# A change to a kernel

A Trainium2 kernel in raw Bass. Each change is traced through the code before it is run; then its result is given, and at the end why.

## The inputs

The reference program's inputs, by name, type and shape:

~~~text
x: float32 [16, 512, 1024]
ctx_2048: float32 [16, 512, 1024]
L0_xattn_ssm_kernel: float32 [64, 1024]
L0_xattn_D: float32 [64]
L0_ffn_router_w: float32 [1024, 32]
L0_ffn_router_bias: float32 [32]
L0_ffn_w_gate: float32 [32, 1024, 512]
L0_ffn_w_up: float32 [32, 1024, 512]
L0_ffn_w_down: float32 [32, 512, 1024]
L0_ffn_sw_gate: float32 [1024, 1024]
L0_ffn_sw_up: float32 [1024, 1024]
L0_ffn_sw_down: float32 [1024, 1024]
~~~

## The kernel

This version passes the check below. Parts that the changes do not touch are left out, as marked.

~~~python
import concourse.bass as bass
from concourse import mybir
from contextlib import ExitStack
F32 = mybir.dt.float32
F32R = mybir.dt.float32r
I32 = mybir.dt.int32
ALU = mybir.AluOpType
ACT = mybir.ActivationFunctionType
AXX = mybir.AxisListType.X
P = 128
B, CH, L = 16, 512, 1024
HD = 8
HEADS = CH // HD
PAIRS = HD * (HD + 1) // 2
LB = L // P
LAGS = HD // 2
XC = HD + LAGS - 1
# ... lines 18 to 24 stand in the diff
EPS = 1e-5
E, EG, GSZ, TKG, K = 32, 8, 4, 4, 8
I, SI = 512, 1024
SCALE = 2.5
RB = 8
LIST = NTOK
LROWS = LIST // P
EXPERT_TILES = NTOK * K // P + E
SH0 = EXPERT_TILES
SH1 = SH0 + NTILE
TILES = SH1 + NTILE
TCOLS = -(-TILES // P)
NE = E + SI // I
GU, DN = 4, 2
UNITS = GU + DN
C_ID, C_TRI, C_ONE = 0, 128, 256
# ... lines 41 to 46 left out
F_EXPERT, F_FIRST, F_ROW = range(3)
# ... lines 48 to 65 left out
        self.sem, self.n = sem, 0
# ... lines 67 to 73 left out
class Step:
    def __init__(self, block, u):
        self.block, self.u = block, u
    def n(self, k):
        return 8 * self.block + (self.u - k)
    def half(self, k):
        return 4 * self.block + (self.u - k) // 2
    def slot(self, k):
        return (self.u - k) % 2
    def on(self, k):
        return not isinstance(self.block, int) or 0 <= self.n(k) < 64
    def past(self, k):
        return self.n(k) if not isinstance(self.block, int) else min(max(self.n(k), 0), 64)
NORM, INS, KVS, CONV, TAIL, OUT, ROUTE = 0, 1, 1, 2, 3, 3, 4
LOOPED = (2, 8)
BLOCKS = 9
STEPS = 68
def walk(eng, step, chain=None):
    for block in range(LOOPED[0]):
        for u in range(8):
            step(Step(block, u))
    with eng.Fori(0, LOOPED[1] - LOOPED[0]) as turn:
        block = turn + LOOPED[0]
        if chain:
            chain.restart(eng)
        for u in range(8):
            step(Step(block, u))
    if chain:
        chain.restart(eng)
    for block in range(LOOPED[1], BLOCKS):
        for u in range(8):
            if 8 * block + u < STEPS:
                step(Step(block, u))
def wait(eng, sem, value):
    if not isinstance(value, int) or value > 0:
        eng.wait_ge(sem, value)
def settle(pool, turns):
    pool.sem_inc(turns, 1)
def list_tile(pool, lists, toki, place, t, listed):
    for k in range(K):
# ... lines 114 to 116 left out
def load_weights(sp, raw, w_ld, gate, up, down, before_unit):
# ... lines 118 to 123 left out
    for q in range(DN):
        before_unit(GU + q)
        sp.dma_start(raw[:, L // P + 2 * q:L // P + 2 * q + 2, :],
# ... lines 127 to 131 left out
def head_rows(t, head):
    v = t.rearrange("b (h c) l -> h c b l", c=HD)
    return v[bass.ds(head, 1)].rearrange("o c b l -> (o c) b l")
def mix_and_route(nc, A, keep):
# ... lines 136 to 138 left out
    with es:
        def sb(name, shape, dt=F32):
            return es.enter_context(nc.sbuf_tensor(name, shape, dt))
        def sem(name):
            return es.enter_context(nc.semaphore(name))
        kT = [sb(f"kT{i}", [P, LB, XC * B]) for i in range(2)]
        qT = [sb(f"qT{i}", [P, LB, XC * B]) for i in range(2)]
        kv = [sb(f"kv{i}", [P, 2, COLS]) for i in range(2)]
        khi = [sb(f"khi{i}", [P, LB, COLS], F32R) for i in range(2)]
# ... lines 148 to 156 stand in the diff
        rws = sb("rws", [P, LB, E])
        biasb = sb("biasb", [P, E])
        junk = sb("junk", [P, L])
        mv_in = sb("mv_in", [P, 2])
        sd_in = sb("sd_in", [P, 3])
        mv_out = sb("mv_out", [P, 2])
        sd_out = sb("sd_out", [P, 3])
        lg = sb("lg", [P, RB, E])
# ... lines 165 to 169 left out
        wn = sb("wn", [P, RB, E])
        key = sb("key", [P, RB, E])
        runs = sb("runs", [P, RB + 1, E])
# ... lines 173 to 191 stand in the diff
            return bass.AP(tensor=v.tensor, offset=v.offset, ap=[list(v.ap[0])] + dims)
        yps = [es.enter_context(nc.psum_tensor(f"yps{i}", [P, 2, 512], F32)) for i in range(2)]
        y4 = es.enter_context(nc.psum_tensor("y4", [P, LB, HALF], F32))
        ps = es.enter_context(nc.psum_tensor("ps", [P, 2 * 512], F32))
        pss = es.enter_context(nc.psum_tensor("pss", [P, 512], F32))
# ... lines 197 to 203 stand in the diff
        mean_out, var_out, sqrt_out = sem("mean_out"), sem("var_out"), sem("sqrt_out")
        scale_in, normed, scale_out, normed2 = (sem("scale_in"), sem("normed"), sem("scale_out"),
                                                sem("normed2"))
        kv_built, kv_high, kv_low = sem("kv_built"), sem("kv_high"), sem("kv_low")
        xin_mm, q_copied = sem("xin_mm"), sem("q_copied")
        y_mm, y4_mm, y_used, y4_used = sem("y_mm"), sem("y4_mm"), sem("y_used"), sem("y4_used")
        reduced = sem("reduced")
        out_mm, out_added = sem("out_mm"), sem("out_added")
        x2T_mm, x2T_copied = sem("x2T_mm"), sem("x2T_copied")
        lg_mm, lg_copied, scored = sem("lg_mm"), sem("lg_copied"), sem("scored")
        chose, rank_mm, rank_used = sem("chose"), sem("rank_mm"), sem("rank_used")
        placed, listed, place_free = sem("placed"), sem("listed"), sem("place_free")
        dve_seq, pool_turns = sem("dve_seq"), sem("pool_turns")
        block = es.enter_context(nc.Block())
        @block.sync
        def _(sp):
            sp.dma_start(kp[:, P - 1:P - 1 + L], kern).then_inc(setup_ld, 16)
            sp.dma_start(sd_in[0:HEADS, 0:1], dvec.rearrange("(h o) -> h o", o=1)).then_inc(setup_ld, 16)
# ... lines 222 to 226 left out
            sp.dma_start(lists[0:E * LIST, :].rearrange("(p n) o -> p (n o)", p=P), zero_i)\
# ... lines 228 to 231 left out
            sp.dma_start(kph, kp_hi.bitcast(F32)).then_inc(kpad_st, 16)
            sp.wait_ge(kp_low, 1)
            sp.dma_start(kpl, kp_lo.bitcast(F32)).then_inc(kpad_st, 16)
# ... lines 235 to 240 stand in the diff
                        sp.wait_ge(kpad_st, 32)
                    wait(sp, y_mm, GROUPS * (n - 1))
                    sp.dma_start(thi[i][:, :].bitcast(F32), kernel_blocks(kph, n)).then_inc(t_ld[i], 16)
                    sp.dma_start(tlo[i][:, :].bitcast(F32), kernel_blocks(kpl, n)).then_inc(t_ld[i], 16)
                if s.on(NORM):
                    n, i = s.n(NORM), s.slot(NORM)
                    wait(sp, kv_built, GROUPS * (n - 1))
                    sp.dma_start(kT[i][:, :, :], ctx[bass.ds(n, 1)].rearrange("o p m c -> (o p) m c"))\
                        .then_inc(k_ld[i], 16)
# ... lines 250 to 258 stand in the diff
                    sp.dma_start(xnd[bass.ds(s.n(OUT) * P, P), :], xn2[s.slot(OUT)][:, :])\
                        .then_inc(xn_st[s.slot(OUT)], 16)
            walk(sp, step)
            sp.wait_ge(x2_st, 16 * NTILE)
            for i in range(2):
                sp.wait_ge(xn_st[i], 16 * NTILE // 2)
        @block.gpsimd
        def _(pool):
            def pair_products(s, q):
# ... lines 268 to 270 left out
                if q == 0:
                    pool.wait_ge(k_ld[s.slot(KVS)], 16 * (s.half(KVS) + 1))
                wait(pool, kv_low, GROUPS * n + q - 1)
                row = XC * B
                pool.tensor_tensor(kv[q % 2][:, :, 0:MAIN].rearrange("p r (d c) -> p r d c", d=LAGS),
                                   view(kk, 2 * q, 0, [[row, 2], [0, LAGS], [1, P]]),
                                   view(kk, 2 * q, 0, [[row, 2], [B, LAGS], [1, P]]), ALU.mult)
                pool.tensor_tensor(kv[q % 2][:, :, MAIN:COLS],
                                   kk[:, 2 * q:2 * q + 2, 0:HALF], kk[:, 2 * q:2 * q + 2, HALF:2 * HALF],
                                   ALU.mult).then_inc(kv_built, 1)
            def kv_lower(s, q):
# ... lines 282 to 284 left out
                pool.wait_ge(kv_high, GROUPS * n + q + 1)
                pool.tensor_tensor(klo[i][:, 2 * q:2 * q + 2, :], kv[q % 2][:, :, :],
                                   khi[i][:, 2 * q:2 * q + 2, :].bitcast(F32), ALU.subtract).then_inc(kv_low, 1)
            def step(s):
                pair_products(s, 0)
                pair_products(s, 1)
                kv_lower(s, 0)
                pair_products(s, 2)
                kv_lower(s, 1)
# ... lines 294 to 303 stand in the diff
                for t in tiles:
                    list_tile(pool, lists, toki, place, t, listed)
                if RB - 1 in tiles:
                    pool.wait_ge(listed, 16 * RB * K * (r + 1))
                    pool.sem_inc(place_free, 1)
            pool.sem_inc(place_free, 1)
# ... lines 310 to 316 stand in the diff
                if not s.on(KVS):
                    return
                n, i = s.n(KVS), s.slot(KVS)
                act.wait_ge(kv_built, GROUPS * n + q + 1)
                wait(act, y_mm, GROUPS * (n - 1))
                act.activation(khi[i][:, 2 * q:2 * q + 2, :], kv[q % 2][:, :, :], ACT.Copy).then_inc(kv_high, 1)
# ... lines 323 to 329 stand in the diff
            def statistics(src, mv, sd, n, mean, var, root):
                act.activation(junk[:, :], src[:, :], ACT.Copy, scale=-1.0 / L, accum_out=mv[:, 0:1]).then_inc(mean, 1)
                act.wait_ge(mean, n + 1)
                act.activation(junk[:, :], src[:, :], ACT.Square, bias=mv[:, 0:1], accum_out=mv[:, 1:2])\
                    .then_inc(var, 1)
                act.wait_ge(var, n + 1)
                act.activation(sd[:, 0:1], mv[:, 1:2], ACT.Sqrt, scale=1.0 / L,
                               bias=con[:, C_EPS:C_EPS + 1]).then_inc(root, 1)
            def step(s):
                kv_higher(s, 0)
                if s.on(INS):
                    copy_queries(s)
# ... lines 342 to 354 stand in the diff
                    n = s.n(OUT)
                    act.wait_ge(out_added, n + 1)
# ... lines 357 to 375 stand in the diff
            act.wait_ge(kp_ready, 1)
            act.activation(kp_hi, kp, ACT.Copy).then_inc(kp_high, 1)
            act.wait_ge(setup_ld, 80)
            act.wait_ge(kpad_st, 32)
            walk(act, step)
        @block.vector
        def _(dve):
# ... lines 383 to 385 left out
            def scale_and_shift(sd, mv):
                link(dve.reciprocal(sd[:, 1:2], sd[:, 0:1]))
                return dve.tensor_tensor(sd[:, 2:3], mv[:, 0:1], sd[:, 1:2], ALU.mult)
# ... lines 389 to 457 stand in the diff
                two = sb_[:, :, :].rearrange("p t (g a c) -> p (t g) a c", a=2, c=2)
                dve.tensor_tensor(pm[:, :, 0:2], two[:, :, :, 0], two[:, :, :, 1], ALU.max)
                link(dve.tensor_tensor(pm[:, :, 2:4], two[:, :, :, 0], two[:, :, :, 1], ALU.min))
                g = gs[:, :, :].rearrange("p t g -> p (t g)")
                gb = gsel[:, :, :].rearrange("p t g -> p (t g)")
                dve.tensor_tensor(g, pm[:, :, 0], pm[:, :, 1], ALU.max)
                dve.tensor_tensor(gb, pm[:, :, 0], pm[:, :, 1], ALU.min)
                link(dve.tensor_tensor(pm[:, :, 2], pm[:, :, 2], pm[:, :, 3], ALU.max))
                link(dve.tensor_tensor(gb, gb, pm[:, :, 2], ALU.max))
                link(dve.tensor_tensor(g, g, gb, ALU.add))
                other = gs[:, :, :].rearrange("p t (o g) -> p t o g", o=1).to_broadcast([P, RB, EG, EG])
                own = gs[:, :, :].rearrange("p t (g o) -> p t g o", o=1).to_broadcast([P, RB, EG, EG])
                dve.tensor_tensor(cmp8[:, 0], other, own, ALU.is_gt)
                link(dve.tensor_tensor(cmp8[:, 1], other, own, ALU.is_equal))
                before = con[:, C_GT:C_GT + EG * EG].rearrange("p (o g h) -> p o g h", o=1, g=EG)\
                    .to_broadcast([P, RB, EG, EG])
                link(dve.tensor_tensor(cmp8[:, 1], cmp8[:, 1], before, ALU.mult))
                link(dve.tensor_tensor(cmp8[:, 0], cmp8[:, 0], cmp8[:, 1], ALU.add))
                link(dve.tensor_reduce(gsel[:, :, :], cmp8[:, 0], AXX, ALU.add))
                link(dve.tensor_scalar(gsel[:, :, :], gsel[:, :, :], float(TKG), None, ALU.is_lt))
                link(dve.tensor_tensor(msk[:, :, :].rearrange("p t (g c) -> p (t g) c", c=GSZ),
# ... lines 479 to 484 stand in the diff
                link(last)
                for t in range(RB):
                    last = dve.match_replace(rep[:, t, :], top[:, t, :], msk[:, t, :], -3e38)
                link(last)
                dve.tensor_tensor(chosen[:, :, :], rep[:, :, :], msk[:, :, :], ALU.not_equal)\
                    .then_inc(chose, 1)
                dve.wait_ge(chose, r + 1)
                link(dve.tensor_tensor(wn[:, :, :], sc[:, :, :], chosen[:, :, :], ALU.mult))
                link(dve.tensor_reduce(ws[:, :], wn[:, :, :], AXX, ALU.add))
                link(dve.reciprocal(ws[:, :], ws[:, :]))
                link(dve.tensor_tensor(wn[:, :, :], wn[:, :, :],
                                       ws[:, :].rearrange("p (t o) -> p t o", o=1).to_broadcast([P, RB, E]),
                                       ALU.mult))
                link(dve.tensor_scalar(wn[:, :, :], wn[:, :, :], SCALE, None, ALU.mult))
            def count(r):
                dve.wait_ge(rank_mm, r + 1)
                total = pss[:, RB * E:2 * RB * E].rearrange("p (t e) -> p t e", e=E)
                link(dve.tensor_copy(runs[:, 0, :], cnt[:, :]))
                for t in range(RB):
                    link(dve.tensor_tensor(runs[:, t + 1, :], runs[:, t, :], total[:, t, :], ALU.add))
                dve.tensor_copy(cnt[:, :], runs[:, RB, :])
                link(dve.tensor_tensor(key[:, :, :], runs[:, 0:RB, :],
                                       pss[:, 0:RB * E].rearrange("p (t e) -> p t e", e=E), ALU.add))
                dve.tensor_tensor(key[:, :, :], key[:, :, :],
                                  con[:, C_EB:C_EB + E].rearrange("p (o e) -> p o e", o=1)
                                  .to_broadcast([P, RB, E]), ALU.add).then_inc(rank_used, 1)
                dve.wait_ge(rank_used, r + 2)
            def assign(r):
                link(dve.scalar_tensor_tensor(out=key[:, :, :], in0=key[:, :, :], scalar=1.0,
                                              in1=chosen[:, :, :], op0=ALU.add, op1=ALU.mult))
                for t in range(RB):
                    last = dve.max(top[:, t, :], key[:, t, :])
                link(last)
                link(dve.tensor_tensor(wide, key[:, :, :].rearrange("p t (o e) -> p t o e", o=1)
                                       .to_broadcast([P, RB, K, E]),
                                       top[:, :, :].rearrange("p t (k o) -> p t k o", o=1)
                                       .to_broadcast([P, RB, K, E]), ALU.is_equal))
                link(dve.tensor_tensor(wide, wide, wn[:, :, :].rearrange("p t (o e) -> p t o e", o=1)
                                       .to_broadcast([P, RB, K, E]), ALU.mult))
                dve.tensor_reduce(wpick[:, bass.ds(r * RB, RB), :], wide, AXX, ALU.add)
                link(dve.tensor_scalar(vslot[:, bass.ds(r * RB, RB), :], top[:, :, :], -1.0, None, ALU.add))
                dve.wait_ge(place_free, r + 1)
                link(dve.tensor_scalar(place[:, :, :], top[:, :, :], -1.0, None, ALU.add))
                link(dve.tensor_copy(toki[:, :], tokf[:, :]))
                dve.tensor_scalar(tokf[:, :], tokf[:, :], float(RB * P), None, ALU.add)\
                    .then_inc(placed, 1)
# ... lines 531 to 536 stand in the diff
            link(dve.tensor_copy(tokf[:, :], con[:, C_TOK:C_TOK + RB]))
            dve.tensor_tensor(kp[:, P - 1:P], kp[:, P - 1:P], sd_in[0:HEADS, 0:1], ALU.add)\
                .then_inc(kp_ready, 1)
            dve.wait_ge(kp_high, 1)
            dve.tensor_tensor(kp_lo, kp, kp_hi.bitcast(F32), ALU.subtract).then_inc(kp_low, 1)
# ... lines 542 to 556 stand in the diff
                n, sl = s.n(CONV), s.slot(CONV)
                if g == 0:
                    pe.wait_ge(t_ld[sl], 32 * (s.half(CONV) + 1))
                pe.wait_ge(kv_low, GROUPS * n + g + 1)
                wait(pe, y_used, GROUPS * n + g - 1)
                passes = ((thi, khi), (thi, klo), (tlo, khi))
                for lb in (2 * g, 2 * g + 1):
                    for d in range(lb + 1):
                        c = slice(d * P, (d + 1) * P)
                        for i, (tt, kk) in enumerate(passes):
                            last = pe.matmul(yps[g % 2][:, lb % 2, :], tt[sl][:, c], kk[sl][:, lb - d, 0:MAIN],
                                             start=(d == 0 and i == 0), stop=(d == lb and i == 2))
                last.then_inc(y_mm, 1)
            def conv_opposite(s):
                if not s.on(CONV):
# ... lines 572 to 578 stand in the diff
                    for i, (tt, kk) in enumerate(passes):
                        last = pe.matmul(y4[:, d:LB, :], tt[sl][:, c], kk[sl][:, 0:LB - d, MAIN:COLS],
                                         start=(d == 0 and i == 0), stop=(d == LB - 1 and i == 2))
                last.then_inc(y4_mm, 1)
            def step(s):
# ... lines 584 to 619 stand in the diff
                wait(pe, lg_copied, s.past(ROUTE) + int(s.on(ROUTE)))
                m = chosen[:, :, :].rearrange("p t e -> p (t e)")
                pe.matmul(pss[:, 0:RB * E], con[:, C_TRI:C_TRI + P], m, start=True, stop=True)
                pe.matmul(pss[:, RB * E:2 * RB * E], con[:, C_ONE:C_ONE + P], m, start=True, stop=True)\
# ... lines 624 to 626 left out
            ranks(Step(BLOCKS, 0), NTILE // RB - 1)
def routes(s, u, since=2):
    return s.u == u and (not isinstance(s.block, int) or since <= s.block)
def plan(nc, A, keep):
    es = ExitStack()
    with es:
        def sb(name, shape, dt=F32):
            return es.enter_context(nc.sbuf_tensor(name, shape, dt))
        con, vslot, cnt, table = (keep[k] for k in ("con", "vslot", "cnt", "table"))
        orow = keep["orow"]
        fields = sb("fields", [P, TCOLS * P, OFIELDS], I32)
        over = sb("over", [P, EXPERT_TILES])
        rows = sb("rows", [P, EXPERT_TILES])
        nti = sb("nti", [P, E], I32)
# ... lines 641 to 643 left out
        spot = sb("spot", [P, NTILE * K])
        part = sb("part", [P, NTILE * K])
        past = sb("past", [P, TCOLS, NE - 1])
        pastn = sb("pastn", [P, TCOLS, NE - 1])
        ex = sb("ex", [P, TCOLS])
        at = sb("at", [P, TCOLS])
# ... lines 650 to 652 left out
        tab = sb("tab", [P, TCOLS, FIELDS], I32)
        otab = sb("otab", [P, TCOLS, OFIELDS], I32)
# ... lines 655 to 659 left out
        block = es.enter_context(nc.Block())
        @block.gpsimd
        def _(pool):
            for t in range(RB):
                list_tile(pool, A["lists"], keep["toki"], keep["place"], t, last_listed)
            pool.wait_ge(last_listed, 16 * RB * K)
        @block.sync
# ... lines 667 to 679 left out
        @block.vector
        def _(dve):
# ... lines 682 to 684 left out
            link(dve.tensor_scalar(nti[:, :], cnt[:, :], float(P - 1), None, ALU.add))
            link(dve.tensor_scalar(nti[:, :], nti[:, :], P.bit_length() - 1, None, ALU.logical_shift_right))
            link(dve.tensor_scalar(nt[:, 0:E], nti[:, :], 1.0, None, ALU.max))
            link(dve.tensor_tensor_scan(tend[:, 0:E], con[:, C_ONE:C_ONE + E], nt[:, 0:E], 0.0,
                                        ALU.mult, ALU.add))
# ... lines 690 to 716 left out
            dve.tensor_tensor(tab[:, :, F_ROW], rowf[:, :], at[:, :], ALU.add).then_inc(tab_ready, 1)
# ... lines 718 to 729 left out
class Tile:
# ... lines 731 to 735 left out
    def n(self, k=0):
        return self.first + self.u + k + 2 * self.turn
    def slot(self, k=0):
        return (self.first + self.u + k) % 2
    def half(self, k=0):
        return (self.first + self.u + k) // 2 + self.turn
    def on(self, k=0):
        return not self.fixed or 0 <= self.n(k) < TILES
# ... lines 744 to 766 left out
def feed_forward(nc, A, keep):
# ... lines 768 to 770 left out
    with es:
        def sb(name, shape, dt=F32):
            return es.enter_context(nc.sbuf_tensor(name, shape, dt))
        def sem(name):
            return es.enter_context(nc.semaphore(name))
# ... lines 776 to 778 left out
        ident = con[:, C_ID:C_ID + P]
        KX, KH = L // P, I // P
# ... lines 781 to 792 left out
        gps = es.enter_context(nc.psum_tensor("gps", [P, 512], F32))
        ups = es.enter_context(nc.psum_tensor("ups", [P, 512], F32))
        xps = es.enter_context(nc.psum_tensor("xps", [P, 1024], F32))
        hps = es.enter_context(nc.psum_tensor("hps", [P, 512], F32))
        yps = es.enter_context(nc.psum_tensor("yps", [P, 1024], F32))
        hi_gu, lo_gu, hi_dn, lo_dn = sem("hi_gu"), sem("lo_gu"), sem("hi_dn"), sem("lo_dn")
        idx_ld = [sem(f"idx_ld{i}") for i in range(2)]
        x_ld = [sem(f"xg_ld{i}") for i in range(2)]
# ... lines 801 to 803 left out
        pick_ld = [sem(f"pick_ld{k}") for k in range(K // 2)]
# ... lines 805 to 810 left out
        block = es.enter_context(nc.Block())
# ... lines 812 to 816 left out
        def _(sp):
# ... lines 818 to 839 left out
            for i in range(2):
                sp.wait_ge(half_st[i], 16 * NTILE // 2)
# ... lines 842 to 847 left out
        def _(pool):
            def load_list(t, slot, turns):
                row = entry(pool, t, F_ROW, (E + 1) * LROWS - 1)
                wait(pool, x_ld[slot], 16 * turns)
                pool.dma_start(idx[slot][:, :], lists[bass.ds(row * P, P), :]).then_inc(idx_ld[slot], 16)
            def gather(t, slot, turns):
                wait(pool, xT_mm, t - 1 if not isinstance(t, int) else max(t - 1, 0))
                pool.wait_ge(idx_ld[slot], 16 * (turns + 1))
                settle(pool, pool_turns)
                pool.indirect_dma_start(out=xg[slot][:, :], out_offset=None, in_=xnd,
                                        in_offset=bass.IndirectOffsetOnAxis(ap=idx[slot][:, 0:1], axis=0))\
                    .then_inc(x_ld[slot], 16)
            def fetch_picks(m, slot, half):
                if not isinstance(m, int) or m > 0:
                    pool.wait_ge(pick_used, K // 2 * (m - 1) + 1)
# ... lines 863 to 866 left out
                for k in range(K // 2):
                    if not isinstance(m, int) or m > 0:
                        pool.wait_ge(pick_used, K // 2 * (m - 1) + k + 1)
# ... lines 870 to 882 left out
            def store(c, i):
                wait(pool, y_st[i], 16 * c.half(-1))
# ... lines 885 to 889 left out
                pool.indirect_dma_start(out=yd, in_=yrow[i][:, :], in_offset=None,
                                        out_offset=bass.IndirectOffsetOnAxis(ap=yidx[i][:, 0:1], axis=0),
                                        bounds_check=NTOK * K - 1, oob_is_err=False).then_inc(y_st[i], 16)
# ... lines 893 to 902 left out
        def _(act):
# ... lines 904 to 908 left out
            def split_dn(e):
                for q in range(DN):
                    act.wait_ge(w_ld[GU + q], 16 * (e + 1))
                    act.activation(whi[:, KX + 2 * q:KX + 2 * q + 2, :], raw[:, KX + 2 * q:KX + 2 * q + 2, :],
                                   ACT.Copy).then_inc(hi_dn, 1)
            def x_high(t):
                act.wait_ge(xT_mm, t + 1)
                act.activation(xhi[:, :, :].rearrange("p k t -> p (k t)"), xps[:, :], ACT.Copy).then_inc(x_hi, 1)
            def tile(c):
                t = c.n()
                store_sum(c)
                if c.on():
                    act.wait_ge(gu_mm, t + 1)
                    wait(act, hT_mm, t)
# ... lines 923 to 928 left out
                if c.on(-1) and c.part(-1) is None:
                    act.wait_ge(down_mm, t)
                    wait(act, y_st[c.slot(-1)], 16 * c.half(-1))
                    act.activation(yrow[c.slot(-1)][:, 0:512], yps[:, 0:512], ACT.Copy).then_inc(y_act, 1)
                if c.on():
                    act.wait_ge(hT_mm, t + 1)
                    act.activation(hhi[:, :, :].rearrange("p k t -> p (k t)"), hps[:, :], ACT.Copy).then_inc(h_hi, 1)
# ... lines 936 to 942 left out
            def store_sum(c):
                half = c.part(-2)
# ... lines 945 to 951 left out
                act.dma_start(head_rows(out, n), yrow[i][:, :]).then_inc(out_st[i], 16)
# ... lines 953 to 956 left out
            for i in range(2):
                act.wait_ge(out_st[i], 16 * NTILE // 2)
        @block.vector
        def _(dve):
# ... lines 961 to 976 left out
            def add_picks(m, i, turns, half):
                dve.wait_ge(acc_ld[i], 16 * (turns + 1))
                for k in range(K // 2):
                    dve.wait_ge(pick_ld[k], 16 * (m + 1))
                    at = K // 2 * half + k
                    dve.scalar_tensor_tensor(
                        out=yrow[i][:, :], in0=picked[k][:, :],
                        scalar=wpick[:, bass.ds(m - half * NTILE, 1), at:at + 1].rearrange("p o k -> p (o k)"),
                        in1=yrow[i][:, :], op0=ALU.mult, op1=ALU.add).then_inc(pick_used, 1)
                    dve.wait_ge(pick_used, K // 2 * m + k + 1)
            def tile(c):
                t = c.n()
                if c.on():
                    dve.wait_ge(silu_done, t + 1)
                    dve.tensor_tensor(hb[:, :], hb[:, :], ups[:, :], ALU.mult).then_inc(h_done, 1)
# ... lines 992 to 997 left out
                if c.part(-1) is not None:
                    add_picks(c.n(-1 - SH0), i, c.half(-1 - SH0), c.part(-1))
                    dve.wait_ge(down_mm, t)
                    dve.tensor_tensor(yrow[i][:, :], yrow[i][:, :], yps[:, :], ALU.add).then_inc(y_dve, 1)
                elif c.on(-1):
                    dve.wait_ge(down_mm, t)
                    wait(dve, y_st[i], 16 * c.half(-1))
                    dve.tensor_copy(yrow[i][:, 512:1024], yps[:, 512:1024]).then_inc(y_dve, 1)
# ... lines 1006 to 1018 left out
        def _(pe):
# ... lines 1020 to 1026 left out
            def transpose_rows(t, slot, turns):
                pe.wait_ge(x_ld[slot], 16 * (turns + 1))
                for m in range(KX):
                    last = pe.transpose(xps[:, m * P:(m + 1) * P], xg[slot][:, m * P:(m + 1) * P], ident)
                last.then_inc(xT_mm, 1)
            def tile(c):
                t = c.n()
                if c.on():
                    e = expert(pe, t)
                    pe.wait_ge(x_lo, t + 1)
                    wait(pe, h_done, t)
                    for m in range(KX):
                        if m % 2 == 0:
                            pe.wait_ge(lo_gu, GU * e + m // 2 + 1)
                        last = three(xhi[:, m, :], xlo[:, m, :], m, (gps[:, :], ups[:, :]),
                                     m == 0, m == KX - 1)
                    last.then_inc(gu_mm, 1)
                if c.on(1):
                    transpose_rows(c.n(1), c.slot(1), c.half(1))
                if c.on(-1):
                    e = expert(pe, c.n(-1))
                    pe.wait_ge(h_lo, t)
                    if c.part(-2) is None:
                        wait(pe, y_act, c.n(-1))
                    wait(pe, y_dve, c.n(-1))
                    for m in range(KH):
                        if m % 2 == 0:
                            pe.wait_ge(lo_dn, DN * e + m // 2 + 1)
                        last = three(hhi[:, m, :], hlo[:, m, :], KX + m,
                                     (yps[:, 0:512], yps[:, 512:1024]), m == 0, m == KH - 1)
                    last.then_inc(down_mm, 1)
                if c.on():
                    pe.wait_ge(h_done, t + 1)
                    for m in range(KH):
                        last = pe.transpose(hps[:, m * P:(m + 1) * P], hb[:, m * P:(m + 1) * P], ident)
                    last.then_inc(hT_mm, 1)
            transpose_rows(0, 0, 0)
            walk_tiles(pe, tile)
def program(nc, x, ctx, kern, dvec, rw, bias, w_gate, w_up, w_down, sw_gate, sw_up, sw_down,
# ... lines 1066 to 1077 left out
    with ExitStack() as es:
        def sb(name, shape, dt=F32):
            return es.enter_context(nc.sbuf_tensor(name, shape, dt))
# ... lines 1081 to 1112 left out
~~~

## The check

Each version is built for the chip and then run in the instruction-level simulator with its race detector on. The run must end, and the outputs must be finite and agree with the reference within bounds. A version can fail by a data race, a semaphore race, a deadlock, NaN or inf, wrong values, a read of memory that it has not written, or a refusal by the build. The simulator fills memory that was never written with NaN and refuses most reads of bytes that still belong to an earlier tile.

## Change 1, to the kernel above

~~~diff
--- before.py
+++ after.py
@@ -18,7 +18,9 @@
 MAIN = LAGS * HD * B
 HALF = HD // 2 * B
 COLS = PAIRS * B
-SLOTS = HD * HD * B
+PLANE = 2 * HD * B
+ROWS = HD // 2 + 1
+SLOTS = ROWS * PLANE
 GROUPS = LB // 2
 NTOK = B * CH
 NTILE = NTOK // P
@@ -148,9 +150,9 @@
         klo = [sb(f"klo{i}", [P, LB, COLS], F32R) for i in range(2)]
         thi = [sb(f"thi{i}", [P, L], F32R) for i in range(2)]
         tlo = [sb(f"tlo{i}", [P, L], F32R) for i in range(2)]
-        prod = sb("prod", [P, LB // 2, HD * HD * B])
+        prod = [sb(f"prod{i}", [P, 2, SLOTS]) for i in range(2)]
         osb = [sb(f"osb{i}", [P, LB, P]) for i in range(2)]
-        xin = sb("xin", [P, L])
+        xin = [sb(f"xin{i}", [P, L]) for i in range(2)]
         xres = sb("xres", [P, L])
         xn2 = [sb(f"xn2{i}", [P, L]) for i in range(2)]
         x2T = sb("x2T", [P, LB, P])
@@ -173,19 +175,19 @@
         pm = sb("pm", [P, RB * EG, 4])
         gs = sb("gs", [P, RB, EG])
         gsel = sb("gsel", [P, RB, EG])
+        wide4 = sb("wide", [P, RB, K, E])
         top = sb("top", [P, RB, K])
         ws = sb("ws", [P, RB])
         tokf = sb("tokf", [P, RB])
         con, vslot, wpick, cnt = keep["con"], keep["vslot"], keep["wpick"], keep["cnt"]
         toki, place = keep["toki"], keep["place"]
         ident = con[:, C_ID:C_ID + P]
-        kp = prod[0:HEADS, 0:2, :].rearrange("p a b -> p (a b)")[:, 0:P + L]
+        kp = kv[0][0:HEADS, :, :].rearrange("p a b -> p (a b)")
         kp_hi = khi[0][0:HEADS, 0:2, :].rearrange("p a b -> p (a b)")
         kp_lo = klo[0][0:HEADS, 0:2, :].rearrange("p a b -> p (a b)")
-        zero_i = prod[:, 2:4, :].rearrange("p a b -> p (a b)").bitcast(I32)
-        wide = prod[:, 0:2, :].rearrange("p a (k e) -> p (a k e)", e=E)\
-            .rearrange("p (t k e) -> p t k e", t=RB, k=K)
-        cmp8 = prod[:, 0:1, :].rearrange("p a b -> p (a b)")\
+        wide = wide4[:, :, :, :]
+        zero_i = wide4[:, :, :, :].rearrange("p t k e -> p (t k e)").bitcast(I32)
+        cmp8 = wide4[:, 0:RB // 2].rearrange("p t k e -> p (t k e)")\
             .rearrange("p (s t g h) -> p s t g h", s=2, t=RB, g=EG)
         def view(t, block, at, dims):
             v = t[:, block, at:at + 1]
@@ -197,7 +199,7 @@
         setup_ld, kp_zero, kp_ready = sem("setup_ld"), sem("kp_zero"), sem("kp_ready")
         kp_high, kp_low = sem("kp_high"), sem("kp_low")
         kpad_st, lists_st = sem("kpad_st"), sem("lists_st")
-        x_ld, r_ld = sem("x_ld"), sem("r_ld")
+        x_ld, r_ld = [sem(f"x_ld{i}") for i in range(2)], sem("r_ld")
         k_ld, t_ld = [sem(f"k_ld{i}") for i in range(2)], [sem(f"t_ld{i}") for i in range(2)]
         x2_st, xn_st = sem("x2_st"), [sem(f"xn_st{i}") for i in range(2)]
         mean_in, var_in, sqrt_in = sem("mean_in"), sem("var_in"), sem("sqrt_in")
@@ -235,6 +237,10 @@
             def kernel_blocks(padded, n):
                 return bass.AP(tensor=padded.tensor, offset=n * (L + P), ap=[[1, P], [1, L]])
             def step(s):
+                if s.on(NORM):
+                    n, i = s.n(NORM), s.slot(NORM)
+                    wait(sp, xin_mm, n - 1)
+                    sp.dma_start(xin[i][:, :], head_rows(x, n)).then_inc(x_ld[i], 16)
                 if s.on(KVS):
                     n, i = s.n(KVS), s.slot(KVS)
                     if isinstance(n, int) and n == 0:
@@ -250,9 +256,6 @@
                 if s.on(OUT):
                     wait(sp, x2_st, 16 * s.n(OUT))
                     sp.dma_start(xres[:, :], head_rows(x, s.n(OUT))).then_inc(r_ld, 16)
-                if s.on(NORM):
-                    wait(sp, xin_mm, s.n(NORM))
-                    sp.dma_start(xin[:, :], head_rows(x, s.n(NORM))).then_inc(x_ld, 16)
                 if s.on(OUT):
                     sp.wait_ge(normed2, s.n(OUT) + 1)
                     sp.dma_start(x2d[bass.ds(s.n(OUT) * P, P), :], xres[:, :]).then_inc(x2_st, 16)
@@ -294,10 +297,8 @@
                 pair_products(s, 3)
                 kv_lower(s, 2)
                 kv_lower(s, 3)
-                if s.u >= 6 and routes(s, s.u, 1):
-                    list_tokens(s.block - 1, (s.u - 6,))
-                if s.u < 5 and routes(s, s.u, 2):
-                    list_tokens(s.block - 2, ((2,), (3,), (4,), (5,), (6, 7))[s.u])
+                if s.u < 7 and routes(s, s.u, 2):
+                    list_tokens(s.block - 2, ((0,), (1,), (2,), (3,), (4,), (5,), (6, 7))[s.u])
             def list_tokens(r, tiles):
                 pool.wait_ge(placed, r + 1)
                 settle(pool, pool_turns)
@@ -310,7 +311,7 @@
             pool.wait_ge(lists_st, 32)
             pool.wait_ge(kpad_st, 32)
             walk(pool, step)
-            list_tokens(NTILE // RB - 2, (6, 7))
+            list_tokens(NTILE // RB - 2, (4, 5, 6, 7))
         @block.scalar
         def _(act):
             def kv_higher(s, q):
@@ -323,7 +324,7 @@
             def copy_queries(s):
                 n, q = s.n(INS), qT[s.slot(INS)]
                 act.wait_ge(xin_mm, n + 1)
-                wait(act, y_used, GROUPS * (n - 1))
+                wait(act, y4_used, GROUPS * (n - 1))
                 v = ps[:, :].rearrange("p (m t) -> p m t", m=LB)
                 act.activation(q[:, :, 0:P], v, ACT.Copy)
                 act.activation(q[:, :, P:XC * B], v[:, :, 0:XC * B - P], ACT.Copy).then_inc(q_copied, 1)
@@ -342,13 +343,17 @@
                 kv_higher(s, 1)
                 if s.on(NORM):
                     n = s.n(NORM)
-                    act.wait_ge(x_ld, 16 * (n + 1))
+                    act.wait_ge(x_ld[s.slot(NORM)], 16 * (s.half(NORM) + 1))
                     wait(act, scale_in, n)
-                    statistics(xin, mv_in, sd_in, n, mean_in, var_in, sqrt_in)
+                    statistics(xin[s.slot(NORM)], mv_in, sd_in, n, mean_in, var_in, sqrt_in)
                 kv_higher(s, 2)
+                if s.on(ROUTE):
+                    act.wait_ge(x2T_mm, s.n(ROUTE) + 1)
+                    act.activation(x2T[:, :, :].rearrange("p k t -> p (k t)"), ps[:, :], ACT.Copy)\
+                        .then_inc(x2T_copied, 1)
                 if s.on(NORM):
                     act.wait_ge(scale_in, s.n(NORM) + 1)
-                    act.activation(xin[:, :], xin[:, :], ACT.Identity,
+                    act.activation(xin[s.slot(NORM)][:, :], xin[s.slot(NORM)][:, :], ACT.Identity,
                                    bias=sd_in[:, 2:3], scale=sd_in[:, 1:2]).then_inc(normed, 1)
                 kv_higher(s, 3)
                 if s.on(OUT):
@@ -357,19 +362,15 @@
                     wait(act, scale_out, n)
                     statistics(xres, mv_out, sd_out, n, mean_out, var_out, sqrt_out)
                 if s.on(ROUTE):
-                    act.wait_ge(x2T_mm, s.n(ROUTE) + 1)
-                    act.activation(x2T[:, :, :].rearrange("p k t -> p (k t)"), ps[:, :], ACT.Copy)\
-                        .then_inc(x2T_copied, 1)
+                    act.wait_ge(lg_mm, s.n(ROUTE) + 1)
+                    act.activation(lg[:, (s.u - ROUTE) % RB, :], pss[:, 0:E], ACT.Copy)\
+                        .then_inc(lg_copied, 1)
                 if s.on(OUT):
                     act.wait_ge(scale_out, s.n(OUT) + 1)
                     wait(act, xn_st[s.slot(OUT)], 16 * s.half(OUT))
                     wait(act, x2T_mm, s.n(OUT) - 1)
                     act.activation(xn2[s.slot(OUT)][:, :], xres[:, :], ACT.Identity,
                                    bias=sd_out[:, 2:3], scale=sd_out[:, 1:2]).then_inc(normed2, 1)
-                if s.on(ROUTE):
-                    act.wait_ge(lg_mm, s.n(ROUTE) + 1)
-                    act.activation(lg[:, (s.u - ROUTE) % RB, :], pss[:, 0:E], ACT.Copy)\
-                        .then_inc(lg_copied, 1)
                 if routes(s, 3, 1):
                     act.wait_ge(lg_copied, s.n(ROUTE) + 1)
                     act.activation(sc[:, :, :], lg[:, :, :], ACT.Sigmoid).then_inc(scored, 1)
@@ -389,69 +390,66 @@
             def times_queries(s, k, g):
                 if not s.on(k):
                     return
-                n, q, y = s.n(k), qT[s.slot(k)], yps[g % 2]
-                row, at = XC * B, 2 * (g % 2)
+                n, q, y, to = s.n(k), qT[s.slot(k)], yps[g % 2], prod[g % 2]
+                row = XC * B
                 dve.wait_ge(y_mm, GROUPS * n + g + 1)
                 dve.wait_ge(q_copied, n + 1)
-                dve.tensor_tensor(view(prod, at, 0, [[SLOTS, 2], [(HD + 1) * B, LAGS], [1, P]]),
+                dve.tensor_tensor(view(to, 0, 0, [[SLOTS, 2], [2 * (HD + 1) * B, LAGS], [2, P]]),
                                   y[:, :, :].rearrange("p r (d c) -> p r d c", d=LAGS),
                                   view(q, 2 * g, 0, [[row, 2], [0, LAGS], [1, P]]), ALU.mult)
-                dve.tensor_tensor(view(prod, at, 5 * P, [[SLOTS, 2], [P, LAGS - 1], [1, P]]),
+                dve.tensor_tensor(view(to, 0, 1, [[SLOTS, 2], [PLANE, LAGS - 1], [2, P]]),
                                   y[:, :, P:MAIN].rearrange("p r (d c) -> p r d c", d=LAGS - 1),
                                   view(q, 2 * g, B, [[row, 2], [B, LAGS - 1], [1, P]]), ALU.mult)\
                     .then_inc(y_used, 1)
-                dve.wait_ge(y_used, GROUPS * n + g + 1)
-            def opposite_pairs(s, k, h):
+            def opposite_and_sum(s, k, g):
                 if not s.on(k):
                     return
-                n, q = s.n(k), qT[s.slot(k)]
-                y, row, blocks = y4[:, 4 * h:4 * h + 4, :], XC * B, LB // 2
+                n, q, to = s.n(k), qT[s.slot(k)], prod[g % 2]
+                y, row = y4[:, 2 * g:2 * g + 2, :], XC * B
                 dve.wait_ge(y4_mm, n + 1)
-                dve.tensor_tensor(view(prod, 0, (4 * (HD + 1)) * B, [[SLOTS, blocks], [1, HALF]]),
-                                  y, view(q, 4 * h, 0, [[row, blocks], [1, HALF]]), ALU.mult)
-                dve.tensor_tensor(view(prod, 0, HD * B, [[SLOTS, blocks], [(HD + 1) * B, HD // 2], [1, B]]),
+                dve.tensor_tensor(view(to, 0, 2 * 4 * (HD + 1) * B, [[SLOTS, 2], [2, HALF]]),
+                                  y, view(q, 2 * g, 0, [[row, 2], [1, HALF]]), ALU.mult)
+                dve.tensor_tensor(view(to, 0, 2 * HD * B, [[SLOTS, 2], [2 * (HD + 1) * B, HD // 2], [2, B]]),
                                   y.rearrange("p m (c b) -> p m c b", b=B),
-                                  view(q, 4 * h, HALF, [[row, blocks], [B, HD // 2], [1, B]]), ALU.mult)\
+                                  view(q, 2 * g, HALF, [[row, 2], [B, HD // 2], [1, B]]), ALU.mult)\
                     .then_inc(y4_used, 1)
-                dve.wait_ge(y4_used, 2 * n + h + 1)
-            def reduce(s, k, h):
-                if not s.on(k):
-                    return
-                n = s.n(k)
+                dve.wait_ge(y4_used, GROUPS * n + g + 1)
                 wait(dve, out_mm, n - 1)
-                dve.tensor_reduce(osb[s.slot(k)][:, 4 * h:4 * h + 4, :],
-                                  prod[:, :, :].rearrange("p m (t c) -> p m c t", t=HD), AXX, ALU.add)\
-                    .then_inc(reduced, 1)
-                dve.wait_ge(reduced, 2 * n + h + 1)
+                dve.tensor_reduce(osb[s.slot(k)][:, 2 * g:2 * g + 2, :],
+                                  view(to, 0, 0, [[SLOTS, 2], [2, P], [PLANE, ROWS], [1, 2]]),
+                                  mybir.AxisListType.XY, ALU.add).then_inc(reduced, 1)
+                dve.wait_ge(reduced, GROUPS * n + g + 1)
             def step(s):
                 times_queries(s, TAIL, 3)
-                reduce(s, TAIL, 1)
-                if routes(s, 4, 1):
-                    choose(s.block - 1)
-                if routes(s, 5, 1):
+                opposite_and_sum(s, TAIL, 2)
+                times_queries(s, CONV, 0)
+                opposite_and_sum(s, TAIL, 3)
+                if routes(s, 6, 1):
                     count(s.block - 1)
-                times_queries(s, CONV, 0)
                 times_queries(s, CONV, 1)
                 if s.on(NORM):
                     dve.wait_ge(sqrt_in, s.n(NORM) + 1)
                     wait(dve, normed, s.n(NORM))
                     scale_and_shift(sd_in, mv_in).then_inc(scale_in, 1)
-                opposite_pairs(s, CONV, 0)
-                reduce(s, CONV, 0)
+                opposite_and_sum(s, CONV, 0)
+                if routes(s, 4, 1):
+                    choose_groups(s.block - 1)
+                if routes(s, 5, 1):
+                    choose(s.block - 1)
+                if routes(s, 7, 1):
+                    assign(s.block - 1)
+                times_queries(s, CONV, 2)
                 if s.on(OUT):
                     n, xr = s.n(OUT), xres
                     dve.wait_ge(r_ld, 16 * (n + 1))
                     dve.wait_ge(out_mm, n + 1)
                     dve.tensor_tensor(xr[:, :], xr[:, :], ps[:, :], ALU.add).then_inc(out_added, 1)
-                if routes(s, 5, 1):
-                    assign(s.block - 1)
-                times_queries(s, CONV, 2)
+                opposite_and_sum(s, CONV, 1)
                 if s.on(OUT):
                     dve.wait_ge(sqrt_out, n + 1)
                     wait(dve, normed2, n)
                     scale_and_shift(sd_out, mv_out).then_inc(scale_out, 1)
-                opposite_pairs(s, CONV, 1)
-            def choose(r):
+            def choose_groups(r):
                 dve.wait_ge(scored, r + 1)
                 link(dve.tensor_tensor(sb_[:, :, :], sc[:, :, :],
                                        biasb[:, :].rearrange("p (o e) -> p o e", o=1).to_broadcast([P, RB, E]), ALU.add))
@@ -479,6 +477,7 @@
                                        sb_[:, :, :].rearrange("p t (g c) -> p (t g) c", c=GSZ),
                                        gsel[:, :, :].rearrange("p t (g o) -> p (t g) o", o=1)
                                        .to_broadcast([P, RB * EG, GSZ]), ALU.mult))
+            def choose(r):
                 link(dve.tensor_scalar(msk[:, :, :], msk[:, :, :], 0.0, None, ALU.add))
                 for t in range(RB):
                     last = dve.max(top[:, t, :], msk[:, t, :])
@@ -531,6 +530,9 @@
             dve.sem_inc(rank_used, 1)
             dve.memset(kp[:, 0:P - 1], 0.0).then_inc(kp_zero, 1)
             dve.memset(zero_i, 0).then_inc(kp_zero, 1)
+            for to in prod:
+                v = view(to, 0, 3 * PLANE + 1, [[SLOTS, 2], [2, 2 * P]])
+                dve.memset(v, 0.0)
             dve.memset(kp[:, P - 1 + L:P + L], 0.0)
             dve.memset(cnt[:, :], 0.0)
             dve.wait_ge(setup_ld, 80)
@@ -542,15 +544,12 @@
             dve.wait_ge(kp_low, 1)
             dve.wait_ge(lists_st, 32)
             walk(dve, step, seq)
+            choose_groups(NTILE // RB - 1)
             choose(NTILE // RB - 1)
             count(NTILE // RB - 1)
             assign(NTILE // RB - 1)
         @block.tensor
         def _(pe):
-            def free(s, ins_now=0, out_now=0):
-                wait(pe, q_copied, s.past(INS) + ins_now)
-                wait(pe, out_added, s.past(OUT) + out_now)
-                wait(pe, x2T_copied, s.past(ROUTE))
             def conv(s, g):
                 if not s.on(CONV):
                     return
@@ -572,7 +571,7 @@
                     return
                 n, sl = s.n(CONV), s.slot(CONV)
                 pe.wait_ge(kv_low, GROUPS * (n + 1))
-                wait(pe, y4_used, 2 * n)
+                wait(pe, y4_used, GROUPS * n)
                 passes = ((thi, khi), (thi, klo), (tlo, khi))
                 for d in range(LB):
                     c = slice(d * P, (d + 1) * P)
@@ -584,36 +583,41 @@
                 conv(s, 0)
                 if s.on(INS):
                     pe.wait_ge(normed, s.n(INS) + 1)
-                    free(s)
+                    wait(pe, q_copied, s.past(INS))
+                    wait(pe, x2T_copied, s.past(ROUTE))
+                    wait(pe, out_added, s.past(OUT))
                     for m in range(LB):
-                        last = pe.transpose(ps[:, m * P:(m + 1) * P], xin[:, m * P:(m + 1) * P], ident)
+                        last = pe.transpose(ps[:, m * P:(m + 1) * P],
+                                            xin[s.slot(INS)][:, m * P:(m + 1) * P], ident)
                     last.then_inc(xin_mm, 1)
                 conv(s, 1)
                 conv_opposite(s)
-                if s.on(OUT):
-                    pe.wait_ge(reduced, 2 * (s.n(OUT) + 1))
-                    free(s, ins_now=int(s.on(INS)))
-                    for m in range(LB):
-                        last = pe.transpose(ps[:, m * P:(m + 1) * P], osb[s.slot(OUT)][:, m, :], ident)
-                    last.then_inc(out_mm, 1)
-                conv(s, 2)
                 if s.on(ROUTE):
                     pe.wait_ge(normed2, s.n(ROUTE) + 1)
-                    free(s, ins_now=int(s.on(INS)), out_now=int(s.on(OUT)))
+                    wait(pe, q_copied, s.past(INS) + int(s.on(INS)))
+                    wait(pe, out_added, s.past(OUT))
                     for m in range(LB):
                         last = pe.transpose(ps[:, m * P:(m + 1) * P],
                                             xn2[s.slot(ROUTE)][:, m * P:(m + 1) * P], ident)
                     last.then_inc(x2T_mm, 1)
-                conv(s, 3)
+                conv(s, 2)
+                if s.on(OUT):
+                    pe.wait_ge(reduced, GROUPS * (s.n(OUT) + 1))
+                    wait(pe, q_copied, s.past(INS) + int(s.on(INS)))
+                    wait(pe, x2T_copied, s.past(ROUTE) + int(s.on(ROUTE)))
+                    for m in range(LB):
+                        last = pe.transpose(ps[:, m * P:(m + 1) * P], osb[s.slot(OUT)][:, m, :], ident)
+                    last.then_inc(out_mm, 1)
                 if s.on(ROUTE):
                     pe.wait_ge(x2T_copied, s.n(ROUTE) + 1)
                     wait(pe, lg_copied, s.past(ROUTE))
-                    pe.wait_ge(rank_used, s.block + int(s.u > 4))
+                    pe.wait_ge(rank_used, s.block + int(s.u > 5))
                     for m in range(LB):
                         last = pe.matmul(pss[:, 0:E], x2T[:, m, :], rws[:, m, :],
                                          start=(m == 0), stop=(m == LB - 1))
                     last.then_inc(lg_mm, 1)
-                if routes(s, 4, 1):
+                conv(s, 3)
+                if routes(s, 5, 1):
                     ranks(s, s.block - 1)
             def ranks(s, r):
                 pe.wait_ge(chose, r + 1)
~~~

### Trace

1. Hunks in order.
- Constants: PLANE = 256, ROWS = 5, SLOTS = 1280.
- Buffers: `prod` becomes two `[P, 2, 1280]`, `xin` becomes two, and `wide4` is new. `kp` moves into `kv[0]`; `zero_i`, `wide` and `cmp8` move into `wide4`.
- `x_ld` becomes a pair.
- Sync queue: the `xin` load goes first in the step and waits `xin_mm, n - 1`.
- Pool: listing moves to u = 0..6 of block r+2, with tail (4,5,6,7).
- Scalar: `copy_queries` waits `y4_used`; the `x2T` copy moves earlier, and the `lg` copy moves before `normed2`.
- Vector: `opposite_and_sum` replaces two helpers, `choose` is split, and routing sits at u = 4, 5, 6, 7. The odd slots of planes 3 and 4 are memset.
- Tensor: `free` is dropped. The `ps` order becomes INS, ROUTE, OUT; `y4_used` counts by 4; `ranks` is at u = 5.

2. Does the interleaved `prod` get every slot filled? Even slots are position p at address 2p.
- First product: 144d + c gives 0–127, 144–271, 288–415, 432–559.
- Second opposite product: 128 + 144d + b gives 128–143, 272–287, 416–431, 560–575.
- First opposite product starts at 2·576 and gives 576–639.
- All 640 even positions are written once. Odd slots of planes 0, 1, 2 come from `[PLANE, LAGS - 1], [2, P]` at 1.
- Odd slots of planes 3 and 4 come from the memset at 769, step 2, count 256, last address 1279, inside 1280.
- The old slots 5·128 + 128d + c reduce into column c, as do the new ones. No gap and no NaN.

3. Is the reduction legal and correct? The input dims after the partition are [1280,2], [2,128], [256,5], [1,2], which is four. The output is `[P, 2, 128]`, and XY takes the last two. The Trainium skill's SBUF page gives operands as start plus step/count pairs in a 4-D layout, so four fit. The products keep at most three free dims, as s3s3d3 for two-input instructions asks. Each product takes one PSUM input and one SBUF input.

4. Who orders `prod` on the vector queue, now that the wait on `y_used` is gone? The sequence is C0→prod0, C1→prod1, sum C0, C2→prod0, sum C1. In the next step it is T3→prod1, sum T2, C0→prod0, sum T3, C1→prod1.
- Each sum waits `y4_used, GROUPS * n + g + 1` before the reduce. The product is earlier on this FIFO engine, so that wait covers it.
- Each reduce is followed by `dve.wait_ge(reduced, ...)`, before any overwrite.
- Counts: for tile n the sums run g = 0, 1, then 2, 3 in the next step before C0 of n+1. The values 4n+1..4n+4 are met in order. `y_used` likewise runs T3 = 4n+4, then C0.

5. Is `kp` in `kv[0]` safe? Its size is 2·576 = 1152 = P + L. The scalar read ends at `kp_high`, the vector read at `kp_low`, and the `kpl` store follows `kp_low`. Pool waits `kpad_st, 32` before its first `pair_products`. That closes it. `zero_i` is 8·8·32 = 2048 words, equal to 32·8192/128. Vector waits `lists_st, 32` before `walk`, so `wide4` is free for routing. `cmp8` needs 2·8·64 = 1024 = 4·256.

6. `xin` slots. At step m the load of tile m waits `xin_mm ≥ m - 1`, so tile m-2 in the same slot has been transposed. That follows its in-place normalisation through `normed`. Scalar waits `x_ld[slot] ≥ 16·(half+1)`: tile 0 gives 16 on sem 0, tile 1 gives 16 on sem 1, tile 2 gives 32 on sem 0. One load per semaphore is in flight, which avoids the skill's shared-semaphore hazard for DMA.

7. Can `ps` banks collide? In step m:
- INS waits `q_copied` m-1, `x2T_copied` m-4 and `out_added` m-3, all earlier readers.
- ROUTE waits `q_copied` m, so this step's scalar read is over.
- OUT waits `x2T_copied` m-3, which is this step's copy.
- The next INS waits `out_added` m-2, which is this step's vector read.
- At the ends `past` clamps to 0 and 64, and `int(s.on(...))` adds nothing when off. At m = 67 only ROUTE is on, and it waits 64 and 64.

8. `qT` reuse: tile m-1 overwrites m-3's slot. The wait `y4_used ≥ 4(m-2)` is met by sum T3 of m-3, and T3's product is earlier on the queue. `conv_opposite` of tile m-2 waits `y4_used ≥ 4(m-2)`, so no vector read of the `y4` bank is left.

9. Is there a cycle within step m?
- Tensor conv 0 needs products of step m-1. Vector T3, sum T2 and C0 need conv 0 and earlier work.
- INS needs scalar step m-1. `copy_queries` needs `xin_mm` and sum T3.
- Conv 1 needs T3, and `conv_opposite` needs sum T3. ROUTE needs `normed2` from step m-1.
- Scalar copies `x2T` without waiting on anything later. Vector C1 needs conv 1 and gives `scale_in`.
- Conv 2 needs C0, and OUT needs `reduced` from sum T3. Vector C2 then `out_added` need conv 2 and OUT.
- Scalar statistics, then `lg` copy, need `out_added` and `lg_mm`; `lg_mm` precedes conv 3 and needs nothing of those statistics.
- Vector sum C1 then waits `sqrt_out`, and `normed2` follows. Every edge points forward.

10. `pss` and routing, block b.
- Scored at u = 3, `choose_groups` at 4, `choose` at 5. `ranks` comes after conv 3 at 5 and waits `chose` and `lg_copied`. That `lg` copy depends on vector C2, after `choose`, and not on `ranks`.
- `count` at 6 waits `rank_mm` and raises `rank_used` to b+1. Tensor waits b for u ≤ 5 and b+1 for u > 5. At block 0 the first `sem_inc` gives 1; block 1 u = 6 needs 2, which `count(0)` gives; block 8 needs 8, from `count(6)`.
- `msk`, `chosen`, `wn` and `key` have no writer between their stages. `chosen` is next written a block later, after `rank_mm` was awaited.

11. Lists: `assign(b-1)` at u = 7 waits `place_free ≥ b`. Block 1 needs 1, the initial increment. Block 2 needs 2, from listing r = 0 through u = 6 of block 2. Final `assign(7)` needs 8 = 1 + seven lists. Pool at block 8 lists tiles 0–3 of r = 6, then the tail lists 4–7. The pool wait on `placed` points one step back, so no cycle forms.

12. `xn2`, `x2T` and `sc` reuse. `xn2` waits `x2T_mm ≥ m - 4`, the transpose of tile m-5. The write of `x2T` follows `x2T_mm`, which comes after the previous `lg` matmul on the in-order tensor queue. `sc` is rewritten a block after `choose` read it. All close.

13. Space: growth is 20480 - 16384 + 8192 + 4096 = 16384 B per partition. Printed large buffers: `kT`/`qT` 22528, `kv` 9216, `khi`/`klo` 73728, `thi`/`tlo` 16384, `prod` 20480, `osb` 8192, `xin` 8192, `xres` 4096, `xn2` 8192, `x2T` 4096, `junk` 4096, `wide` 8192. They sum to 187392. Routing buffers add roughly 12 KiB, and `keep` an amount whose declarations are left out. The usable size is about 212992, so the total cannot be formed; this stays the open risk.

14. Weighing: the ordering, counts and coverage all close. The riskiest new access is the four-dim reduction over `prod`. It is closed by the memset of planes 3 and 4 and by `dve.wait_ge(y4_used, GROUPS * n + g + 1)`. The residual danger is a build refusal for space from undeclared `keep` tensors. The forecast is a pass.

Verdict before the run: it passes the check (chance of passing: 80 in 100).

### Result

The version passed the check. It also gave the right result on a Trainium2 chip.

## Why change 1 passed

A near version failed with a data race:

~~~text
RaceCondition: Single-core race (core 0)
WRITE(qT0) without proper synchronization with prior op READ(qT0) which is DVE instruction #30, but this WRITE is only synchronized with DVE instructions through #29.
Prior Instruction I-2795 : DVE TensorTensor wait:S[y4_mm]>=1 out=[dt.float32@prod0_set+1152:[[2560, 128], [1280, 2], [2, 64]]] in=[dt.float32@y4_set+256:[[512, 128], [1, 128]], dt.float32@qT0_set+704:[[1408, 128], [176, 2], [1, 64]]] op=AluOpType.mult 
Current Instruction I-1693 : ACT Activation wait:S[y_used]>=4 out=[dt.float32@qT0_set:[[1408, 128], [176, 8], [1, 128]]] in=[dt.float32@ps_set:[[1024, 128], [1, 1024]], 0, 1, 0] func=ActivationFunctionType.Copy 
~~~

From that version to this one:

~~~diff
--- before.py
+++ after.py
@@ -325,5 +325,5 @@
                 n, q = s.n(INS), qT[s.slot(INS)]
                 act.wait_ge(xin_mm, n + 1)
-                wait(act, y_used, GROUPS * (n - 1))
+                wait(act, y4_used, GROUPS * (n - 1))
                 v = ps[:, :].rearrange("p (m t) -> p m t", m=LB)
                 act.activation(q[:, :, 0:P], v, ACT.Copy)
@@ -478,6 +478,6 @@
                                        gsel[:, :, :].rearrange("p t (g o) -> p (t g) o", o=1)
                                        .to_broadcast([P, RB * EG, GSZ]), ALU.mult))
+            def choose(r):
                 link(dve.tensor_scalar(msk[:, :, :], msk[:, :, :], 0.0, None, ALU.add))
-            def choose(r):
                 for t in range(RB):
                     last = dve.max(top[:, t, :], msk[:, t, :])
~~~

The easiest break is the reuse of `qT`. The change moves the opposite products of groups 2 and 3 into the next step, after `times_queries(s, TAIL, 3)`. The fourth `y_used` increment of a tile is therefore no longer the last read of its `qT` slot.

The near version still waited `y_used`. For tile 2 that is `y_used` >= 4, met by tile 0's T3 product, DVE #29. The message names the next read, DVE #30: an opposite product writing `prod0` and reading `qT0` at 704 = 4·176, which is group 2 of tile 0. The Scalar write into `qT0` was ordered only through #29.

The passing line `wait(act, y4_used, GROUPS * (n - 1))` needs 4 at tile 2, and only group 3's opposite product of tile 0 gives the fourth. T3 and the other reads stand earlier on the Vector queue.

Before this change, `opposite_pairs(s, CONV, 1)` preceded T3, so `y_used` covered every read. The rule comes from the code and the message: the wait must cover the last reader. The other line moved between the two versions, the `msk` add, does not touch `qT`.

The trace in hindsight. Step 8 decided it: it recounts `y4_used ≥ 4(m-2)` as met by the last sum of tile m-3 and notes that T3's product is earlier. It does not say that the old `y_used` wait would now fail.

Step 4 is false in "then 2, 3 in the next step before C0 of n+1". The code runs `opposite_and_sum(s, TAIL, 2)`, then `times_queries(s, CONV, 0)`, then `opposite_and_sum(s, TAIL, 3)`, as the same step lists earlier. Group 3's sum comes after C0 of n+1 and before sum C0, so the counts still rise in order.

Step 13 rested on left-out declarations; the build's pass settles the space doubt, and the four-dim reduction of step 3.

To carry over. When a change moves some readers of a double-buffered tile later than others, check that the wait of the overwriting engine covers the reader that is now last.
